# A change to a kernel

A Trainium2 kernel in Tile for eight cores. Each change is traced through the code before it is run; then its result is given, and at the end why.

## The inputs

From the reference program:

~~~python
kernel_name = 'mk_adaln_d2_jaxref_r4_4a64d1'
~~~

The reference program's inputs, by name, type and shape, before any split over the cores:

~~~text
L0_attn_x: bfloat16 [4, 2048, 256]
L0_attn_W_qk: bfloat16 [512, 256]
L0_attn_b_qk: bfloat16 [512]
L0_attn_lepe_w: bfloat16 [256, 1, 3]
L0_attn_lepe_b: bfloat16 [256]
L0_ffn_Win: bfloat16 [256, 64]
L0_ffn_bin_: bfloat16 [64]
L0_ffn_W1: bfloat16 [64, 16]
L0_ffn_b1: bfloat16 [64, 16]
L0_ffn_W2: bfloat16 [64, 16]
L0_ffn_b2: bfloat16 [64]
L0_ffn_Wout: bfloat16 [64, 256]
L0_ffn_bout: bfloat16 [256]
L0_c: bfloat16 [4, 256]
L0_wmod: bfloat16 [256, 1536]
L1_attn_Wq: bfloat16 [256, 256]
L1_attn_Wk: bfloat16 [256, 256]
L1_attn_Wv: bfloat16 [256, 256]
L1_attn_Wp: bfloat16 [256, 256]
L1_attn_bp: bfloat16 [256]
L1_ffn_w_gate: bfloat16 [704, 256]
L1_ffn_w_up: bfloat16 [704, 256]
L1_ffn_w_down: bfloat16 [256, 704]
L1_c: bfloat16 [4, 256]
L1_wmod: bfloat16 [256, 1536]
~~~

## The kernel

This version passes the check below. Parts that the changes do not touch are left out, as marked.

~~~python
import concourse.bass as bass
import concourse.tile as tile
from concourse import mybir
from concourse.libnrt import (
    PhysicalAddress,
    get_dma_mask_from_physical,
    logical_to_physical_core_id,
)
from concourse.kernels.custom_comms.operand import DstId, remote_transfer
dt = mybir.dt
# ... lines 11 to 17 stand in the diff
TWO22 = 1.5 * 4194304.0
def input_shard_spec():
    b = ("core_a", "core_b")
    return {
        "L0_attn_x": (b, "hbm", None),
        "L0_c": (b, None),
        "L1_c": (b, None),
    }
def phys_ids(slot):
    return [logical_to_physical_core_id(lg, slot, trn_type="TRN2") for lg in range(NODE)]
def peer_of(arm, rank_of):
    phys = phys_ids(arm.node_id_4 & 1)
    me_l = phys.index(arm.pa.phys)
    me_r = me_l % 8
    to_r = rank_of(me_r)
    pd = phys[me_l - me_r + to_r]
    mask = get_dma_mask_from_physical(arm.pa.phys, pd)
    pa = PhysicalAddress.from_phys(pd)
    return me_r, DstId(rid=pa.rid, pnc=pa.pnc), mask
def p2p(tc, name, src, dst_of, rank_of, acquire, n_from, nsend=16):
    same = phys_ids(0) == phys_ids(1)
    with tc.collective(replica_groups=CHIP, shared_outs=[acquire], sems=1, stream=name) as cc:
        for arm in tc.SwitchCoreId([mybir.EngineType.Pool], n=NODE if same else 4 * NODE):
            me, to, mask = peer_of(arm, rank_of)
            eng = [e for e in range(16) if mask >> e & 1][:nsend]
            assert len(eng) == nsend, (me, mask)
            cc.remote_dma_fused([
                remote_transfer(
                    dst_ids=[to], dma_engine_mask=sum(1 << e for e in eng),
                    remote_sem=cc.sems[0].sem, src=src, dst=dst_of(me),
                )
            ])
            if n_from(me):
                cc.wait_inc(cc.sems[0], n_from(me) * nsend, acquire=[acquire])
def kernel(tc, ins, outs):
    nc = tc.nc
    V, S, G, T = nc.vector, nc.scalar, nc.gpsimd, nc.tensor
    out = outs[0]
    xin = ins["L0_attn_x"]
    PSUM = bass.MemoryType.PSUM
    NT = 8
    cp_cm = tc.tile_pool(name="const", bufs=1)
    cp = cp_cm.__enter__()
    l0_cm = tc.tile_pool(name="l0", bufs=1)
    l0 = l0_cm.__enter__()
    xb = cp.tile([128, NT, 256], BF16, name="xb")
# ... lines 64 to 71 left out
    for l in range(2):
        w = l0.tile([128, 2, 1536], BF16, name=f"wm{l}", tag="wm")
        nc.gpsimd.dma_start(out=w[:], in_=ins[f"L{l}_wmod"][:, :].rearrange("(k p) c -> p k c", p=128))
        wm.append(w)
    wl1 = {}
    for n in ("q", "k", "v", "p"):
        w = l0.tile([128, 2, 256], BF16, name=f"w{n}")
        nc.scalar.dma_start(out=w[:], in_=ins[f"L1_attn_W{n}"][:, :].rearrange("(t p) c -> p t c", p=128))
        wl1[n] = w
# ... lines 81 to 90 left out
    for i, n in enumerate(("W1", "b1", "W2")):
# ... lines 92 to 105 left out
    wgu = []
    for n in ("gate", "up"):
        w = cp.tile([128, 6, 256], BF16, name=f"w{n}")
# ... lines 109 to 111 left out
        wgu.append(w)
    wdn = cp.tile([128, 2, 704], BF16, name="wdn")
    nc.gpsimd.dma_start(out=wdn[:], in_=ins["L1_ffn_w_down"][:, :].rearrange("(t p) c -> p t c", p=128))
    idf = cp.tile([128, 128], F32, name="idf")
    V.memset(idf[:], 1.0)
    G.affine_select(out=idf[:], in_=idf[:], pattern=[[-1, 128]], compare_op=ALU.is_equal, fill=0.0, base=0, channel_multiplier=1)
    idb = cp.tile([128, 128], BF16, name="idb")
    V.tensor_copy(out=idb[:], in_=idf[:])
    mask8 = cp.tile([128, 8], F32, name="mask8")
    V.memset(mask8[:], 1.0)
    G.affine_select(out=mask8[:], in_=mask8[:], pattern=[[-16, 8]], compare_op=ALU.is_ge, fill=0.0, base=0, channel_multiplier=1)
    G.affine_select(out=mask8[:], in_=mask8[:], pattern=[[16, 8]], compare_op=ALU.is_ge, fill=0.0, base=15, channel_multiplier=-1)
    ones = cp.tile([128, 128], F32, name="ones")
    V.memset(ones[:], 1.0)
    sel = cp.tile([128, 4, 32], F32, name="sel")
    V.memset(sel[:], 1.0)
    G.affine_select(out=sel[:], in_=sel[:], pattern=[[-32, 4], [0, 32]], compare_op=ALU.is_equal, fill=0.0, base=-16, channel_multiplier=1)
    nlo = cp.tile([128, 1], F32, name="nlo")
    V.memset(nlo[:], -1.0)
    G.affine_select(out=nlo[:], in_=nlo[:], pattern=[[0, 1]], compare_op=ALU.is_ge, fill=0.0, base=-64, channel_multiplier=1)
    nshift = cp.tile([128, 1], F32, name="nshift")
    V.memset(nshift[:], -SHIFT)
    par = cp.tile([128, 8, 2], F32, name="par")
# ... lines 135 to 137 left out
    fl = cp.tile([128, 2], F32, name="fl")
    pid = nc.vector.partition_id()
    V.tensor_copy(out=fl[:], in_=par[:, bass.ds(pid, 1), :].rearrange("p a b -> p (a b)"))
    def rsqrt(out_ap, var_ap, pool, n):
# ... lines 142 to 144 left out
        V.tensor_scalar(out=v[:], in0=var_ap, scalar1=1e-5, scalar2=None, op0=ALU.add)
        V.tensor_scalar(out=y[:].bitcast(I32), in0=v[:].bitcast(I32), scalar1=1, scalar2=None, op0=ALU.logical_shift_right)
        V.tensor_scalar(out=y[:].bitcast(I32), in0=y[:].bitcast(I32), scalar1=-1.0, scalar2=float(0x5F3759DF), op0=ALU.mult, op1=ALU.add)
        for it in range(3):
            V.tensor_tensor(out=t[:], in0=y[:], in1=y[:], op=ALU.mult)
            V.tensor_tensor(out=t[:], in0=t[:], in1=v[:], op=ALU.mult)
            V.tensor_scalar(out=t[:], in0=t[:], scalar1=-0.5, scalar2=1.5, op0=ALU.mult, op1=ALU.add)
            V.tensor_tensor(out=out_ap if it == 2 else y[:], in0=y[:], in1=t[:], op=ALU.mult)
    def ln_params(views, pool, P=128):
        n = len(views)
        st = pool.tile([128, n, 6], F32, name="ln_st")
        mv = pool.tile([128, n, 2], F32, name="ln_mv")
        r = pool.tile([128, n], F32, name="ln_r")
        m = pool.tile([128, n], F32, name="ln_m")
        for i, x_ in enumerate(views):
            V.bn_stats(out=st[:, i, :], in_=x_)
            V.bn_aggr(out=mv[:, i, :], in_=st[:, i, :])
        rsqrt(r[:], mv[:, :, 1], pool, n)
        V.scalar_tensor_tensor(out=m[:], in0=mv[:, :, 0], scalar=-1.0, in1=r[:], op0=ALU.mult, op1=ALU.mult)
        return r, m
    def quant(pool, x_, o_, nb, post, tiny=False):
        n = nb * 16
        xv = x_.rearrange("p (b k) -> p b k", k=16)
        am = pool.tile([128, nb], F32, name=f"q_am{nb}")
        V.tensor_reduce(out=am[:], in_=xv, axis=AX.X, op=ALU.max, apply_absolute_value=True)
        V.tensor_scalar(out=am[:], in0=am[:], scalar1=1.0 / 6.0, scalar2=1e-12, op0=ALU.mult, op1=ALU.max)
        inv = pool.tile([128, nb], F32, name=f"q_inv{nb}")
        V.reciprocal(out=inv[:], in_=am[:])
        xn = pool.tile([128, n], F32, name=f"q_xn{nb}")
        V.tensor_scalar(out=inv[:], in0=inv[:], scalar1=1.0 - 2.0 ** -23, scalar2=None, op0=ALU.mult)
        V.tensor_tensor(out=xn[:].rearrange("p (b k) -> p b k", k=16), in0=xv, in1=inv[:].unsqueeze(2).to_broadcast([128, nb, 16]), op=ALU.mult)
        mg = pool.tile([128, n], F32, name=f"q_mg{nb}")
        V.tensor_scalar(out=mg[:].bitcast(I32), in0=xn[:].bitcast(I32), scalar1=0x7F800000, scalar2=None, op0=ALU.bitwise_and)
        V.tensor_scalar(out=mg[:], in0=mg[:], scalar1=1.0, scalar2=TWO22, op0=ALU.max, op1=ALU.mult)
        V.tensor_tensor(out=xn[:], in0=xn[:], in1=mg[:], op=ALU.add)
        V.tensor_tensor(out=xn[:], in0=xn[:], in1=mg[:], op=ALU.subtract)
        if post != 1.0:
            V.tensor_scalar(out=am[:], in0=am[:], scalar1=post, scalar2=None, op0=ALU.mult)
        V.tensor_tensor(out=o_.rearrange("p (b k) -> p b k", k=16), in0=xn[:].rearrange("p (b k) -> p b k", k=16), in1=am[:].unsqueeze(2).to_broadcast([128, nb, 16]), op=ALU.mult)
    def signclamp(pool, ap, n):
        a = pool.tile([128, n], F32, name=f"sc{n}")
        V.tensor_scalar(out=a[:], in0=ap, scalar1=-1.0, scalar2=None, op0=ALU.mult)
        V.tensor_tensor(out=a[:], in0=a[:], in1=ap, op=ALU.max)
        V.tensor_scalar(out=a[:], in0=a[:], scalar1=0.25, scalar2=None, op0=ALU.max)
        s = pool.tile([128, n], F32, name=f"ss{n}")
# ... lines 190 to 205 stand in the diff
    ps = ps_cm.__enter__()
    modC = []
    for l in range(2):
        pc = ps.tile([128, 512], F32, name="pA")
        pcb = pc[:].bitcast(BF16)
        T.transpose(pcb[:, 0:2], c2[0:2, l, :], idb[0:2, 0:2])
        sc = wk.tile([128, 2], F32, name="sc")
        V.tensor_copy(out=sc[:], in_=pcb[:, 0:2])
        th = wk.tile([128, 2], F32, name="th")
        S.activation(th[:], sc[:], AF.Tanh, scale=0.5)
        V.tensor_scalar(out=th[:], in0=th[:], scalar1=1.0, scalar2=0.5, op0=ALU.add, op1=ALU.mult)
        V.tensor_tensor(out=sc[:], in0=sc[:], in1=th[:], op=ALU.mult)
        hl = wk.tile([128, 2, 2], BF16, name="hl")
        V.tensor_copy(out=hl[:, 0, :], in_=sc[:])
        V.tensor_tensor(out=hl[:, 1, :], in0=sc[:], in1=hl[:, 0, :], op=ALU.subtract)
        rep = wk.tile([128, 2, 2, 128], BF16, name="rep")
        V.tensor_copy(out=rep[:], in_=hl[:].unsqueeze(3).to_broadcast([128, 2, 2, 128]))
        for j in range(3):
            pm = ps.tile([128, 512], F32, name="pA")
            n = 0
            for k in range(2):
                for h in range(2):
                    T.matmul(pm[:], rep[:, h, k, :], wm[l][:, k, 512 * j:512 * j + 512], start=(n == 0), stop=(n == 3))
                    n += 1
            S.copy(out=modB[l][:, 2 * j:2 * j + 2, :].rearrange("p a b -> p (a b)"), in_=pm[:])
        for i in (2, 5):
            signclamp(wk, modB[l][:, i, :], 256)
        for i in (1, 4):
            V.tensor_scalar(out=modB[l][:, i, :], in0=modB[l][:, i, :], scalar1=1.0, scalar2=None, op0=ALU.add)
        mc = cp.tile([128, 6, 2], F32, name=f"modC{l}")
        pm = ps.tile([128, 512], F32, name="pA")
        for i in range(6):
            for k in range(2):
                T.transpose(pm[:, 2 * i + k:2 * i + k + 1], modB[l][0:1, i, 128 * k:128 * k + 128], idf[0:1, 0:1])
        V.tensor_copy(out=mc[:].rearrange("p a b -> p (a b)"), in_=pm[:, 0:12])
        modC.append(mc)
    SA, CA, GA, SB, CB, GB = range(6)
    def wtrans(dst_fn, src, nt, eng=None):
        for t in range(nt):
            for k in range(2):
                pw = ps.tile([128, 512], F32, name="pA")
                pwb = pw[:].bitcast(BF16)
                T.transpose(pwb[:, 0:128], src[:, t, 128 * k:128 * k + 128], idb[:])
                dst_fn(k, t, pwb[:, 0:128])
    WqkT = l0.tile([128, 2, 512], F32, name="WqkT")
    wtrans(lambda k, t, p: V.tensor_copy(out=WqkT[:, k, 128 * t:128 * t + 128], in_=p), wqk0, 4)
    pr = ps.tile([128, 512], F32, name="pA")
    prb = pr[:].bitcast(BF16)
    T.transpose(prb[:, 0:10], rows[:], idb[0:10, 0:10])
    T.transpose(prb[:, 16:40], r24[:], idb[0:24, 0:24])
    colC = cp.tile([128, 40], F32, name="colC")
    V.tensor_copy(out=colC[:, 0:10], in_=prb[:, 0:10])
    V.tensor_copy(out=colC[:, 16:40], in_=prb[:, 16:40])
# ... lines 259 to 262 left out
    def rowbcast(dst, i0):
        pb = ps.tile([128, 512], F32, name="pA")
        for k in range(2):
            dg = wk.tile([128, 128], F32, name="dg")
            V.tensor_scalar(out=dg[:], in0=idf[:], scalar1=colC[:, i0 + k:i0 + k + 1], scalar2=None, op0=ALU.mult)
            T.matmul(pb[:, 128 * k:128 * k + 128], ones[:], dg[:], start=True, stop=True)
        V.tensor_copy(out=dst[:], in_=pb[:, 0:256])
# ... lines 270 to 273 left out
    V.tensor_tensor(out=lbB[:], in0=lbB[:], in1=modB[0][:, GA, :], op=ALU.mult)
    V.tensor_tensor(out=boB[:], in0=boB[:], in1=modB[0][:, GB, :], op=ALU.mult)
    V.tensor_tensor(out=bpB[:], in0=bpB[:], in1=modB[1][:, GA, :], op=ALU.mult)
    lwf = l0.tile([128, 2, 3], F32, name="lwf")
    V.tensor_tensor(out=lwf[:], in0=lw[:], in1=modC[0][:, GA, :].unsqueeze(2).to_broadcast([128, 2, 3]), op=ALU.mult)
    cdg = l0.tile([128, 2, 3, 128], F32, name="cdg")
    for k in range(2):
        for t in range(3):
            V.tensor_scalar(out=cdg[:, k, t, :], in0=idf[:], scalar1=lwf[:, k, t:t + 1], scalar2=None, op0=ALU.mult)
    winD = l0.tile([128, 2, 2, 64], F32, name="winD")
    V.tensor_copy(out=winD[:], in_=win[:].unsqueeze(2).to_broadcast([128, 2, 2, 64]))
    m64 = wk.tile([128, 64], F32, name="m64")
    V.tensor_tensor(out=m64[:], in0=idf[:, 0:64], in1=idf[:, 64:128], op=ALU.add)
    Wex = l0.tile([128, 64, 16], F32R, name="Wex")
    V.tensor_tensor(out=Wex[:], in0=m64[:].unsqueeze(2).to_broadcast([128, 64, 16]), in1=w1d[:].unsqueeze(1).to_broadcast([128, 64, 16]), op=ALU.mult)
    Wct = l0.tile([128, 8, 32], F32, name="Wct")
    V.memset(Wct[:], 0.0)
    for j in range(8):
        o = 8 * (j % 2)
        V.tensor_scalar(out=Wct[:, j, o:o + 8], in0=mask8[:], scalar1=colC[:, 32 + j:33 + j], scalar2=None, op0=ALU.mult)
    binf = l0.tile([128, 1], F32, name="binf")
    V.tensor_copy(out=binf[:], in_=bin2[:])
    b2f = l0.tile([128, 1], F32, name="b2f")
# ... lines 297 to 317 stand in the diff
            pwb = pw[:].bitcast(BF16)
            T.transpose(pwb[:, 0:128], wpp[:, t, 4 * g:4 * g + 4, :].rearrange("p a b -> p (a b)"), idb[:])
            V.tensor_tensor(out=WpT[:, g, 128 * t:128 * t + 128], in0=pwb[:, 0:128], in1=modB[1][:, GA, 128 * t:128 * t + 128], op=ALU.mult)
    hT = l0.tile([128, 2, 1026], F32, name="hT")
    xnr = l0.tile([128, NT, 2, 130], F32, name="xnr")
    V.memset(xnr[:, :, :, 128:130], 1.0)
    r0, m0 = ln_params([xb[:, t, :] for t in range(NT)], wk)
    for t in range(NT):
        V.tensor_scalar(out=xnr[:, t, :, 0:128], in0=xb[:, t, :].rearrange("p (k c) -> p k c", k=2), scalar1=r0[:, t:t + 1], scalar2=m0[:, t:t + 1], op0=ALU.mult, op1=ALU.add)
    def to_chan(dst, src_of, t4, mc, sh, sc_, off):
        for k in range(2):
            pt = ps.tile([128, 512], F32, name="pA")
            for j in range(4):
                T.transpose(pt[:, 128 * j:128 * j + 128], src_of(4 * t4 + j, k), idf[:])
            S.activation(dst[:, k, off + 512 * t4:off + 512 * t4 + 512], pt[:], AF.Identity, scale=mc[:, sc_, k:k + 1], bias=mc[:, sh, k:k + 1])
    for t4 in range(2):
        to_chan(hT, lambda t, k: xnr[:, t, k, 0:128], t4, modC[0], SA, CA, 1)
    kv_ps = [ps.tile([128, 512], F32, name=f"pkv{k}", bufs=1) for k in range(2)]
    for t in range(NT):
        pk = ps.tile([128, 512], F32, name="pA")
        for k in range(2):
            T.matmul(pk[:, 0:256], hT[:, k, 1 + 128 * t:129 + 128 * t], WqkT[:, k, 256:512], start=(k == 0), stop=(k == 1))
        y = wk.tile([128, 256], F32, name="ky")
        V.tensor_tensor(out=y[:], in0=pk[:, 0:256], in1=bkB[:], op=ALU.add)
        e = wk.tile([128, 256], F32, name="ke")
        em = wk.tile([128, 256], F32, name="kem")
        V.tensor_scalar(out=em[:], in0=y[:], scalar1=0.0, scalar2=None, op0=ALU.min)
        S.activation(e[:], em[:], AF.Exp)
        kf = wk.tile([128, 256], F32, name="kf")
        V.scalar_tensor_tensor(out=kf[:], in0=y[:], scalar=0.0, in1=e[:], op0=ALU.max, op1=ALU.add)
        for k in range(2):
            T.matmul(kv_ps[k][:, 0:130], kf[:, 128 * k:128 * k + 128], xnr[:, t, k, :], start=(t == 0), stop=(t == NT - 1))
    snd = l0.tile([128, 2, 132], F32, name="snd")
    for k in range(2):
        V.tensor_copy(out=snd[:, k, 0:130], in_=kv_ps[k][:, 0:130])
        V.tensor_copy(out=snd[:, k, 130:131], in_=hT[:, k, 1024:1025])
        V.tensor_copy(out=snd[:, k, 131:132], in_=hT[:, k, 1:2])
    rcv = cp.tile([128, 2, 132], F32, name="rcv")
    V.memset(rcv[:], 0.0)
    p2p(tc, "kv", snd[:].rearrange("p a b -> p (a b)"), lambda me: rcv[:].rearrange("p a b -> p (a b)"), lambda r: r ^ 1, rcv[:].rearrange("p a b -> p (a b)"), lambda me: 1)
    qT = l0.tile([128, 2, 1024], F32, name="qT")
    for t4 in range(2):
        for m in range(2):
            pq = ps.tile([128, 512], F32, name="pA")
            for k in range(2):
                T.matmul(pq[:], WqkT[:, k, 128 * m:128 * m + 128], hT[:, k, 1 + 512 * t4:513 + 512 * t4], start=(k == 0), stop=(k == 1))
            em = wk.tile([128, 512], F32, name="qem", bufs=1)
            V.tensor_scalar(out=em[:], in0=pq[:], scalar1=colC[:, m:m + 1], scalar2=0.0, op0=ALU.add, op1=ALU.min)
            e = wk.tile([128, 512], F32, name="qe", bufs=1)
            S.activation(e[:], em[:], AF.Exp)
            r = wk.tile([128, 512], F32, name="qr", bufs=1)
            V.tensor_scalar(out=r[:], in0=pq[:], scalar1=colC[:, m:m + 1], scalar2=0.0, op0=ALU.add, op1=ALU.max)
            V.tensor_tensor(out=qT[:, m, 512 * t4:512 * t4 + 512], in0=r[:], in1=e[:], op=ALU.add)
    kvs = l0.tile([128, 2, 130], F32, name="kvs")
    V.tensor_tensor(out=kvs[:], in0=snd[:, :, 0:130], in1=rcv[:, :, 0:130], op=ALU.add)
    for k in range(2):
        V.tensor_scalar(out=hT[:, k, 0:1], in0=rcv[:, k, 130:131], scalar1=fl[:, 0:1], scalar2=None, op0=ALU.mult)
        V.tensor_scalar(out=hT[:, k, 1025:1026], in0=rcv[:, k, 131:132], scalar1=fl[:, 1:2], scalar2=None, op0=ALU.mult)
    kvb = l0.tile([128, 2, 128], F32, name="kvb")
    ksb = l0.tile([128, 2, 8], F32, name="ksb")
    for k in range(2):
        cs = slice(128 * k, 128 * k + 128)
        u = wk.tile([128, 128], F32, name="kvu")
        V.tensor_tensor(out=u[:], in0=kvs[:, k, 0:128], in1=modB[0][:, CA, cs], op=ALU.mult)
        u2 = wk.tile([128, 128], F32, name="kvu2")
        V.scalar_tensor_tensor(out=u2[:], in0=modB[0][:, SA, cs], scalar=kvs[:, k, 128:129], in1=u[:], op0=ALU.mult, op1=ALU.add)
        V.scalar_tensor_tensor(out=u[:], in0=u2[:], scalar=1.0 / 2048.0, in1=modB[0][:, GA, cs], op0=ALU.mult, op1=ALU.mult)
        V.tensor_tensor(out=kvb[:, k, :].rearrange("p (a b) -> p a b", b=16), in0=u[:].rearrange("p (a b) -> p a b", b=16), in1=mask8[:].unsqueeze(2).to_broadcast([128, 8, 16]), op=ALU.mult)
        V.tensor_scalar(out=ksb[:, k, :], in0=mask8[:], scalar1=kvs[:, k, 128:129], scalar2=1.0 / 2048.0, op0=ALU.mult, op1=ALU.mult)
    dn_ps = ps.tile([128, NT, 16], F32, name="pdn", bufs=1)
    zz = l0.tile([128, NT, 16], F32, name="zz")
    for t in range(NT):
        for k in range(2):
            T.matmul(dn_ps[:, t, 8 * k:8 * k + 8], qT[:, k, 128 * t:128 * t + 128], ksb[:, k, :], start=True, stop=True, skip_group_check=True)
    zf = zz[:].rearrange("p a b -> p (a b)")
    V.tensor_scalar(out=zf, in0=dn_ps[:].rearrange("p a b -> p (a b)"), scalar1=1e-6, scalar2=None, op0=ALU.add)
    zr = l0.tile([128, NT, 16], F32, name="zr")
    V.reciprocal(out=zr[:].rearrange("p a b -> p (a b)"), in_=zf)
    for t in range(NT):
        pn = ps.tile([128, 512], F32, name="pA")
        pe = ps.tile([128, 512], F32, name="pB")
        for k in range(2):
            ks = slice(128 * k, 128 * k + 128)
            T.matmul(pn[:, ks], qT[:, k, 128 * t:128 * t + 128], kvb[:, k, :], start=True, stop=True, skip_group_check=True)
            for s in range(3):
                T.matmul(pe[:, ks], hT[:, k, 128 * t + s:128 * t + s + 128], cdg[:, k, s, :], start=(s == 0), stop=(s == 2), skip_group_check=True)
        u = wk.tile([128, 256], F32, name="au")
        V.tensor_tensor(out=u[:].rearrange("p (h d) -> p h d", d=16), in0=pn[:, 0:256].rearrange("p (h d) -> p h d", d=16), in1=zr[:, t, :].unsqueeze(2).to_broadcast([128, 16, 16]), op=ALU.mult)
        V.tensor_tensor(out=u[:], in0=u[:], in1=pe[:, 0:256], op=ALU.add)
        u2 = wk.tile([128, 256], F32, name="au2")
        G.tensor_tensor(out=u2[:], in0=xb[:, t, :], in1=lbB[:], op=ALU.add)
        V.tensor_tensor(out=xres[:, t, :], in0=u[:], in1=u2[:], op=ALU.add)
    def norm_tiles(dstt, views, pool):
        r, m = ln_params(views, pool)
        for i, x_ in enumerate(views):
            V.tensor_scalar(out=dstt[:, i, 0:256], in0=x_, scalar1=r[:, i:i + 1], scalar2=m[:, i:i + 1], op0=ALU.mult, op1=ALU.add)
    fT = l0.tile([128, 2, 1024], F32, name="fT", tag="xnr")
    for t4 in range(2):
        xn = wk.tile([128, 4, 256], F32, name="xn4", bufs=1)
        norm_tiles(xn, [xres[:, 4 * t4 + j, :] for j in range(4)], wk)
        to_chan(fT, lambda t, k, xn=xn: xn[:, t % 4, 128 * k:128 * k + 128], t4, modC[0], SB, CB, 0)
        p_s = ps.tile([128, 512], F32, name="pA")
        for k in range(2):
            T.matmul(p_s[:], winD[:, k, :, :].rearrange("p a b -> p (a b)"), fT[:, k, 512 * t4:512 * t4 + 512], start=(k == 0), stop=(k == 1))
        s2 = wk.tile([128, 512], F32, name="s2", bufs=1)
        V.tensor_scalar(out=s2[:], in0=p_s[:], scalar1=binf[:, 0:1], scalar2=None, op0=ALU.add)
        shi = wk.tile([128, 512], F32R, name="shi", bufs=1)
        V.tensor_copy(out=shi[:], in_=s2[:])
        shl = wk.tile([128, 512], F32R, name="shl", bufs=1)
        V.scalar_tensor_tensor(out=shl[:], in0=shi[:].bitcast(F32), scalar=nlo[:, 0:1], in1=s2[:], op0=ALU.mult, op1=ALU.add)
        pg = ps.tile([128, 512], F32, name="pg", bufs=1)
        hid = []
        for j in range(8):
            px = ps.tile([128, 512], F32, name="pB")
            T.matmul(px[:], Wex[:, 8 * j:8 * j + 8, :].rearrange("p a b -> p (a b)"), shl[:], start=True, stop=True)
            hd = wk.tile([128, 512], F32, name="hid", bufs=3)
            if j % 2 == 0:
                S.activation(hd[:], px[:], AF.Relu, bias=colC[:, 24 + j:25 + j])
            else:
                V.tensor_scalar(out=hd[:], in0=px[:], scalar1=colC[:, 24 + j:25 + j], scalar2=0.0, op0=ALU.add, op1=ALU.max)
            c = j // 2
            T.matmul(pg[32 * c:32 * c + 32, :], Wct[:, j, :], hd[:], start=(j % 2 == 0), stop=(j % 2 == 1), tile_position=(0, 32 * c), skip_group_check=True)
        gs = wk.tile([128, 512], F32, name="gs", bufs=1)
        V.tensor_scalar(out=gs[:], in0=pg[:], scalar1=b2f[:, 0:1], scalar2=None, op0=ALU.add)
        for j in range(4):
            t = 4 * t4 + j
            po = ps.tile([128, 512], F32, name="pA")
# ... lines 445 to 477 stand in the diff
    for t in range(NT):
        projv(h1, t, 0)
    for t4 in range(2):
        projk(h1o, t4, 1024)
    for t in range(NT):
        projv(h1o, t, 8)
# ... lines 484 to 604 stand in the diff
~~~

## The check

Each version is built for the chip and then run in the instruction-level simulator with its race detector on. The run must end, and the outputs must be finite and agree with the reference within bounds. A version can fail by a data race, a semaphore race, a deadlock, NaN or inf, wrong values, a read of memory that it has not written, or a refusal by the build. The simulator fills memory that was never written with NaN and refuses most reads of bytes that still belong to an earlier tile. Tile gives a tile its slot at its first write; tiles of one tag take their slots in the order in which the code first writes them, while other ready work may be reordered; a deadlock over slots is found when the kernel is built.

## Change 1, to the kernel above

~~~diff
--- before.py
+++ after.py
@@ -11,7 +11,7 @@
 AF = mybir.ActivationFunctionType
 ALU = mybir.AluOpType
 AX = mybir.AxisListType
-F32, F32R, BF16, I32 = dt.float32, dt.float32r, dt.bfloat16, dt.int32
+F32, F32R, BF16, F16, I32 = dt.float32, dt.float32r, dt.bfloat16, dt.float16, dt.int32
 NODE = 128
 CHIP = [list(range(8))]
 SHIFT = 70.0
@@ -190,16 +190,18 @@
         V.tensor_scalar(out=s[:], in0=ap, scalar1=0.0, scalar2=2.0, op0=ALU.is_ge, op1=ALU.mult)
         V.scalar_tensor_tensor(out=ap, in0=s[:], scalar=-1.0, in1=a[:], op0=ALU.add, op1=ALU.mult)
     xres = cp.tile([128, NT, 256], F32, name="xres")
-    KT = cp.tile([128, 2, 2048], F32, name="KT")
+    KT = cp.tile([128, 4, 2048], F16, name="KT")
     VT = cp.tile([128, 16, 16, 17], F32, name="VT")
     G.memset(VT[:, :, :, 16:17], 1.0)
     modB = [cp.tile([128, 6, 256], F32, name=f"modB{l}") for l in range(2)]
-    WqP = l0.tile([128, 2, 2, 2, 4, 2, 16], F32, name="WqP")
-    WkT = l0.tile([128, 2, 256], F32, name="WkT")
-    V.memset(WqP[:], 0.0)
-    WvT = l0.tile([128, 2, 256], F32, name="WvT")
+    WqP = l0.tile([128, 2, 16, 2, 16], BF16, name="WqP")
+    WkP = l0.tile([128, 2, 16, 2, 16], BF16, name="WkP")
+    WvT = l0.tile([128, 2, 256], BF16, name="WvT")
     WpT = cp.tile([128, 4, 256], F32, name="WpT")
-    QT = cp.tile([128, 4, 1024], F32, name="QT")
+    QA = cp.tile([128, 4, 1024], F16, name="QA")
+    QB = cp.tile([128, 4, 1024], F16, name="QB")
+    nlor = cp.tile([128, 1], F32, name="nlor")
+    V.tensor_reduce(out=nlor[:], in_=idf[:].rearrange("p (r u d) -> p r u d", u=2, d=16)[:, :, 1, :], axis=AX.XY, op=ALU.add, negate=True)
     w2_cm = tc.tile_pool(name="wk", bufs=2)
     wk = w2_cm.__enter__()
     ps_cm = tc.tile_pool(name="ps", bufs=2, space=PSUM)
@@ -297,21 +299,17 @@
     V.tensor_copy(out=b2f[:], in_=b2p[:])
     WoG = l0.tile([128, 256], F32, name="WoG")
     V.tensor_tensor(out=WoG[:], in0=woutp[:], in1=modB[0][:, GB, :], op=ALU.mult)
-    def padq(k, t, p):
-        pv = p.rearrange("p (r s d) -> p r s d", s=2, d=16)
-        for i in range(2):
-            V.tensor_copy(out=WqP[:, k, t, i, :, i, :], in_=pv[:, :, i, :])
-    wtrans(padq, wl1["q"], 2)
-    wtrans(lambda k, t, p: V.tensor_copy(out=WkT[:, k, 128 * t:128 * t + 128], in_=p), wl1["k"], 2)
+    def dup(w):
+        def f(k, t, p):
+            V.tensor_copy(out=w[:, k, 8 * t:8 * t + 8, :, :], in_=p.rearrange("p (r d) -> p r d", d=16).unsqueeze(2).to_broadcast([128, 8, 2, 16]))
+        return f
+    wtrans(dup(WqP), wl1["q"], 2)
+    wtrans(dup(WkP), wl1["k"], 2)
     wtrans(lambda k, t, p: V.tensor_copy(out=WvT[:, k, 128 * t:128 * t + 128], in_=p), wl1["v"], 2)
     wpp = l0.tile([128, 2, 16, 32], BF16, name="wpp")
     V.memset(wpp[:], 0.0)
     for t in range(2):
-        pv = wl1["p"][:, t, :].rearrange("p (f r s d) -> p f r s d", f=2, s=2, d=16)
-        for f in range(2):
-            for i in range(2):
-                g = 2 * f + i
-                V.tensor_copy(out=wpp[:, t, 4 * g:4 * g + 4, 0:16], in_=pv[:, f, :, i, :])
+        V.tensor_copy(out=wpp[:, t, :, 0:16], in_=wl1["p"][:, t, :].rearrange("p (r d) -> p r d", d=16))
     for t in range(2):
         for g in range(4):
             pw = ps.tile([128, 512], F32, name="pA")
@@ -445,33 +443,54 @@
             T.matmul(po[:, 0:256], gs[:, 128 * j:128 * j + 128], WoG[:], start=True, stop=True)
             G.tensor_tensor(out=xres[:, t, :], in0=xres[:, t, :], in1=boB[:], op=ALU.add)
             V.tensor_tensor(out=xres[:, t, :], in0=xres[:, t, :], in1=po[:, 0:256], op=ALU.add)
-    h1 = l0.tile([128, 2, 1024], F32, name="h1", tag="hT")
-    h1o = l0.tile([128, 2, 1024], F32, name="h1o", tag="qT")
-    G.memset(h1o[:], 0.0)
+    h1 = l0.tile([128, 2, 2, 2, 512], F16, name="h1", tag="hT")
+    h1o = l0.tile([128, 2, 2, 2, 512], F16, name="h1o", tag="qT")
+    G.memset(h1o[:].rearrange("p a b c d -> p (a b c d)"), 0.0)
+    def flat(ap):
+        return ap.rearrange("p a b c -> p (a b c)")
+    def hilo_cols(dst, t4, src_of):
+        for k in range(2):
+            pt = ps.tile([128, 512], F32, name="pA")
+            for j in range(4):
+                T.transpose(pt[:, 128 * j:128 * j + 128], src_of(4 * t4 + j, k), idf[:])
+            sc_, sh = modC[1][:, CA, k:k + 1], modC[1][:, SA, k:k + 1]
+            hf = wk.tile([128, 512], F32, name="hf", tag="qe", bufs=1)
+            S.activation(hf[:], pt[:], AF.Identity, scale=sc_, bias=sh)
+            S.activation(dst[:, t4, 0, k, :], pt[:], AF.Identity, scale=sc_, bias=sh)
+            V.tensor_tensor(out=dst[:, t4, 1, k, :], in0=hf[:], in1=dst[:, t4, 0, k, :], op=ALU.subtract)
+    def mm4(o, lhs_of, rhs_of):
+        n = 0
+        for e in range(2):
+            for k in range(2):
+                T.matmul(o, lhs_of(e, k), rhs_of(e, k), start=(n == 0), stop=(n == 3))
+                n += 1
+    def projq(t4):
+        cs = slice(512 * t4, 512 * t4 + 512)
+        for g in range(4):
+            pq = ps.tile([128, 512], F32, name="pA")
+            mm4(pq[:], lambda e, k: WqP[:, k, 4 * g:4 * g + 4, :, :].rearrange("p a b c -> p (a b c)"), lambda e, k: h1[:, t4, e, k, :])
+            S.copy(out=QA[:, g, cs], in_=pq[:])
+            V.tensor_tensor(out=QB[:, g, cs], in0=pq[:], in1=QA[:, g, cs], op=ALU.subtract)
+    def projk(src, t4, off):
+        cs = slice(off + 512 * t4, off + 512 * t4 + 512)
+        for g in range(4):
+            pq = ps.tile([128, 512], F32, name="pA")
+            mm4(pq[:], lambda e, k: WkP[:, k, 4 * g:4 * g + 4, :, :].rearrange("p a b c -> p (a b c)"), lambda e, k: src[:, t4, e, k, :])
+            khi = wk.tile([128, 512], F16, name="khi", tag="ke")
+            (S.copy if g % 2 else V.tensor_copy)(out=khi[:], in_=pq[:])
+            V.scalar_tensor_tensor(out=KT[:, g, cs], in0=khi[:], scalar=nlor[:, 0:1], in1=pq[:], op0=ALU.mult, op1=ALU.add)
+    def projv(src, t, off):
+        pv_ = ps.tile([128, 512], F32, name="pB")
+        ts = slice(128 * (t % 4), 128 * (t % 4) + 128)
+        mm4(pv_[:, 0:256], lambda e, k: src[:, t // 4, e, k, ts], lambda e, k: WvT[:, k, :])
+        V.tensor_copy(out=VT[:, off + t, :, 0:16], in_=pv_[:, 0:256].rearrange("p (h d) -> p h d", d=16))
     for t4 in range(2):
         xn = wk.tile([128, 4, 256], F32, name="xn4", bufs=1)
         norm_tiles(xn, [xres[:, 4 * t4 + j, :] for j in range(4)], wk)
-        to_chan(h1, lambda t, k, xn=xn: xn[:, t % 4, 128 * k:128 * k + 128], t4, modC[1], SA, CA, 0)
-    p2p(tc, "h1", h1[:].rearrange("p a b -> p (a b)"), lambda me: h1o[:].rearrange("p a b -> p (a b)"), lambda r: r ^ 1, h1o[:].rearrange("p a b -> p (a b)"), lambda me: 1)
+        hilo_cols(h1, t4, lambda t, k, xn=xn: xn[:, t % 4, 128 * k:128 * k + 128])
+    p2p(tc, "h1", h1[:].rearrange("p a b c d -> p (a b c d)"), lambda me: h1o[:].rearrange("p a b c d -> p (a b c d)"), lambda r: r ^ 1, h1o[:].rearrange("p a b c d -> p (a b c d)"), lambda me: 1)
     for t in range(NT):
         G.tensor_tensor(out=xres[:, t, :], in0=xres[:, t, :], in1=bpB[:], op=ALU.add)
-    def projq(t4):
-        for g in range(4):
-            pq = ps.tile([128, 512], F32, name="pA")
-            for k in range(2):
-                T.matmul(pq[:], WqP[:, k, g // 2, g % 2, :, :, :].rearrange("p a b c -> p (a b c)"), h1[:, k, 512 * t4:512 * t4 + 512], start=(k == 0), stop=(k == 1))
-            (S.copy if g % 2 else V.tensor_copy)(out=QT[:, g, 512 * t4:512 * t4 + 512], in_=pq[:])
-    def projk(src, t4, off):
-        for f in range(2):
-            pq = ps.tile([128, 512], F32, name="pA")
-            for k in range(2):
-                T.matmul(pq[:], WkT[:, k, 128 * f:128 * f + 128], src[:, k, 512 * t4:512 * t4 + 512], start=(k == 0), stop=(k == 1))
-            (S.copy if f % 2 else V.tensor_copy)(out=KT[:, f, off + 512 * t4:off + 512 * t4 + 512], in_=pq[:])
-    def projv(src, t, off):
-        pv_ = ps.tile([128, 512], F32, name="pB")
-        for k in range(2):
-            T.matmul(pv_[:, 0:256], src[:, k, 128 * t:128 * t + 128], WvT[:, k, :], start=(k == 0), stop=(k == 1))
-        V.tensor_copy(out=VT[:, off + t, :, 0:16], in_=pv_[:, 0:256].rearrange("p (h d) -> p h d", d=16))
     for t4 in range(2):
         projq(t4)
         projk(h1, t4, 0)
@@ -484,121 +503,141 @@
     ps_cm.__exit__(None, None, None)
     w2_cm.__exit__(None, None, None)
     l0_cm.__exit__(None, None, None)
+    CHUNKS = [(0, 512), (512, 256), (768, 256)]
     gp_cm = tc.tile_pool(name="gp", bufs=1)
     gp = gp_cm.__enter__()
     wgT = [gp.tile([128, 2, 704], F32R, name=f"wgT{i}") for i in range(2)]
     wdT = gp.tile([128, 6, 256], BF16, name="wdT")
-    gath = gp.tile([128, 8, NT, 256], BF16, name="gath")
-    G.memset(gath[:], 0.0)
-    oall = gp.tile([128, NT, 256], BF16, name="oall")
-    with tc.tile_pool(name="pS", bufs=2, space=PSUM) as pS, tc.tile_pool(name="pV", bufs=1, space=PSUM) as pV, \
-            tc.tile_pool(name="pM", bufs=1, space=PSUM) as pM, tc.tile_pool(name="eb", bufs=3) as eb, \
-            tc.tile_pool(name="w3", bufs=1) as w3:
-        NQ = 512
-        PVt = pV.tile([128, NQ], F32, name="PVt")
-        V.memset(PVt[:], 0.0)
+    gath, oall = [], []
+    for c, (q0, nq) in enumerate(CHUNKS):
+        gt = gp.tile([128, 8, nq // 128, 256], BF16, name=f"gath{c}")
+        G.memset(gt[:], 0.0)
+        gath.append(gt)
+        oall.append(gp.tile([128, nq // 128, 256], BF16, name=f"oall{c}"))
+    w3_cm = tc.tile_pool(name="w3", bufs=1)
+    w3 = w3_cm.__enter__()
+    def quant_weights(pM):
         for i in range(2):
             for t in range(6):
                 q = w3.tile([128, 256], F32, name="xq")
                 xf = w3.tile([128, 256], F32, name="hb")
-                V.tensor_copy(out=xf[:], in_=wgu[i][:, t, :])
+                G.tensor_copy(out=xf[:], in_=wgu[i][:, t, :])
                 quant(w3, xf[:], q[:], 16, 1.0)
                 n = 128 if t < 5 else 64
+                pw = pM.tile([128, 512], F32, name="pm")
                 for k in range(2):
-                    pw = pM.tile([128, 512], F32, name="pm")
-                    T.transpose(pw[:, 0:n], q[0:n, 128 * k:128 * k + 128], idf[0:n, 0:n])
-                    V.tensor_copy(out=wgT[i][:, k, 128 * t:128 * t + n], in_=pw[:, 0:n])
+                    T.transpose(pw[:, 128 * k:128 * k + n], q[0:n, 128 * k:128 * k + 128], idf[0:n, 0:n])
+                V.tensor_copy(out=wgT[i][:, :, 128 * t:128 * t + n], in_=pw[:, 0:256].rearrange("p (k c) -> p k c", k=2)[:, :, 0:n])
         for t in range(2):
-            q = w3.tile([128, 704], F32, name="gu0")
+            q = w3.tile([128, 704], F32, name="wq")
             xf = w3.tile([128, 704], F32, name="th")
-            V.tensor_copy(out=xf[:], in_=wdn[:, t, :])
+            G.tensor_copy(out=xf[:], in_=wdn[:, t, :])
             quant(w3, xf[:], q[:], 44, 1.0)
             for j in range(6):
                 n = 128 if j < 5 else 64
                 pw = pM.tile([128, 512], F32, name="pm")
                 T.transpose(pw[0:n, 0:128], q[:, 128 * j:128 * j + n], idf[:])
                 V.tensor_tensor(out=wdT[0:n, j, 128 * t:128 * t + 128], in0=pw[0:n, 0:128], in1=modB[1][0:n, GB, 128 * t:128 * t + 128], op=ALU.mult)
-        for qc in range(2):
-            qs = slice(NQ * qc, NQ * qc + NQ)
-            oT = w3.tile([128, 4, NQ], F32, name="oT", bufs=1)
+    def ffn(c, pM, evac):
+        q0, nq = CHUNKS[c]
+        t0, nt = q0 // 128, nq // 128
+        r, m = ln_params([xres[:, t0 + j, :] for j in range(nt)], w3)
+        for j in range(nt):
+            t = t0 + j
+            hb = w3.tile([128, 256], F32, name="hb")
+            V.tensor_scalar(out=hb[:], in0=xres[:, t, :], scalar1=r[:, j:j + 1], scalar2=m[:, j:j + 1], op0=ALU.mult, op1=ALU.add)
+            G.tensor_tensor(out=hb[:], in0=hb[:], in1=modB[1][:, CB, :], op=ALU.mult)
+            G.tensor_tensor(out=hb[:], in0=hb[:], in1=modB[1][:, SB, :], op=ALU.add)
+            xq = w3.tile([128, 256], F32, name="xq")
+            quant(w3, hb[:], xq[:], 16, 1.0)
+            xqT = w3.tile([128, 2, 128], F32R, name="xqT")
+            pt = pM.tile([128, 512], F32, name="pm")
+            for k in range(2):
+                T.transpose(pt[:, 128 * k:128 * k + 128], xq[:, 128 * k:128 * k + 128], idf[:])
+            evac(out=xqT[:].rearrange("p a b -> p (a b)"), in_=pt[:, 0:256])
+            th = w3.tile([128, 704], F32, name="th")
+            for n2 in range(2):
+                cs = slice(352 * n2, 352 * n2 + 352)
+                pg_ = pM.tile([128, 512], F32, name="pm")
+                for k in range(2):
+                    T.matmul(pg_[:, 0:352], xqT[:, k, :], wgT[0][:, k, cs], start=(k == 0), stop=(k == 1))
+                S.activation(th[:, cs], pg_[:, 0:352], AF.Tanh, scale=0.5)
+                V.scalar_tensor_tensor(out=th[:, cs], in0=th[:, cs], scalar=1.0, in1=pg_[:, 0:352], op0=ALU.add, op1=ALU.mult)
+                pu_ = pM.tile([128, 512], F32, name="pm")
+                for k in range(2):
+                    T.matmul(pu_[:, 0:352], xqT[:, k, :], wgT[1][:, k, cs], start=(k == 0), stop=(k == 1))
+                V.scalar_tensor_tensor(out=th[:, cs], in0=th[:, cs], scalar=0.5, in1=pu_[:, 0:352], op0=ALU.mult, op1=ALU.mult)
+            hq = w3.tile([128, 704], BF16, name="hq")
+            quant(w3, th[:], hq[:], 44, 1.0)
+            pb = pM.tile([128, 512], F32, name="pm")
+            pbb = pb[:].bitcast(BF16)
+            hqT = w3.tile([128, 6, 128], BF16, name="hqT")
+            for k in range(6):
+                n = 128 if k < 5 else 64
+                T.transpose(pbb[0:n, 128 * k:128 * k + 128], hq[:, 128 * k:128 * k + n], idb[:])
+            evac(out=hqT[:, 0:5, :].rearrange("p a b -> p (a b)"), in_=pbb[:, 0:640])
+            evac(out=hqT[0:64, 5, :], in_=pbb[0:64, 640:768])
+            pd = pM.tile([128, 512], F32, name="pm")
+            for k in range(6):
+                n = 128 if k < 5 else 64
+                T.matmul(pd[:, 0:256], hqT[0:n, k, :], wdT[0:n, k, :], start=(k == 0), stop=(k == 5))
+            V.tensor_tensor(out=oall[c][:, j, :], in0=xres[:, t, :], in1=pd[:, 0:256], op=ALU.add)
+    def gather(c):
+        q0, nq = CHUNKS[c]
+        gt = gath[c]
+        p2p(tc, f"out{c}", oall[c][:].rearrange("p a b -> p (a b)"), lambda me: gt[:, me, :, :].rearrange("p a b -> p (a b)"), lambda r: 0,
+            gt[:].rearrange("p r a b -> p (r a b)"), lambda me: 8 if me == 0 else 0, nsend=2)
+        ov = out[:, :, :].rearrange("b (h t p) c -> p b h t c", h=2, p=128)
+        t0, nt = q0 // 128, nq // 128
+        for r in range(8):
+            nc.sync.dma_start(out=ov[:, r // 2, r % 2, t0:t0 + nt, :], in_=gt[:, r, :, :])
+    with tc.tile_pool(name="pS", bufs=2, space=PSUM) as pS, tc.tile_pool(name="pV", bufs=1, space=PSUM) as pV, \
+            tc.tile_pool(name="pM", bufs=1, space=PSUM) as pM, tc.tile_pool(name="eb", bufs=3) as eb:
+        PVt = pV.tile([128, 512], F32, name="PVt")
+        V.memset(PVt[:], 0.0)
+        for c, (q0, nq) in enumerate(CHUNKS):
+            qs = slice(q0, q0 + nq)
+            per = 1536 // nq
+            oT = w3.tile([128, 4, 512], F32, name="oT")
             for g in range(4):
                 units = [(kt, h) for kt in range(16) for h in range(4)]
                 pend = []
                 def do_pv(us, E):
                     for u, (kt, h) in enumerate(us):
-                        T.matmul(PVt[32 * h:32 * h + 17, :], VT[:, kt, 8 * (g // 2) + 2 * h + g % 2, :], E[:, u, :], start=(kt == 0), stop=(kt == 15), tile_position=(0, 32 * h), skip_group_check=True)
-                for i in range(0, 64, 3):
-                    us = units[i:i + 3]
-                    Sp = pS.tile([128, 3, NQ], F32, name="Sp")
-                    for u, (kt, h) in enumerate(us):
-                        T.matmul(Sp[:, u, :], KT[32 * h:32 * h + 32, g // 2, 128 * kt:128 * kt + 128], QT[32 * h:32 * h + 32, g, qs], start=True, stop=True, tile_position=(32 * h, 0))
-                    E = eb.tile([128, 3, NQ], F32, name="E")
-                    S.activation(E[:, 0:len(us), :], Sp[:, 0:len(us), :], AF.Exp, scale=0.25, bias=nshift[:, 0:1])
+                        T.matmul(PVt[32 * h:32 * h + 17, 0:nq], VT[:, kt, 4 * g + h, :], E[:, u * nq:u * nq + nq], start=(kt == 0), stop=(kt == 15), tile_position=(0, 32 * h), skip_group_check=True)
+                for i in range(0, 64, per):
+                    us = units[i:i + per]
+                    Sp = pS.tile([128, 1536], F32, name="Sp")
+                    for qq in range(2):
+                        for u, (kt, h) in enumerate(us):
+                            T.matmul(Sp[:, u * nq:u * nq + nq], KT[32 * h:32 * h + 32, g, 128 * kt:128 * kt + 128], (QA, QB)[qq][32 * h:32 * h + 32, g, qs], start=(qq == 0), stop=(qq == 1), tile_position=(32 * h, 0), skip_group_check=True)
+                    E = eb.tile([128, 1536], F32, name="E")
+                    S.activation(E[:, 0:len(us) * nq], Sp[:, 0:len(us) * nq], AF.Exp, scale=0.25, bias=nshift[:, 0:1])
                     pend.append((us, E))
                     if len(pend) > 1:
                         do_pv(*pend.pop(0))
                 do_pv(*pend.pop(0))
-                osb = w3.tile([128, NQ], F32, name="osb")
-                V.tensor_copy(out=osb[:], in_=PVt[:])
-                Db = pM.tile([128, NQ], F32, name="pm")
-                T.matmul(Db[:], sel[:].rearrange("p a b -> p (a b)"), osb[:], start=True, stop=True)
-                rc = w3.tile([128, NQ], F32, name="rc")
-                V.reciprocal(out=rc[:], in_=Db[:])
-                V.tensor_tensor(out=oT[:, g, :], in0=osb[:], in1=rc[:], op=ALU.mult)
-            for j in range(4):
-                t = 4 * qc + j
-                po = pM.tile([128, NQ], F32, name="pm")
+                osb = w3.tile([128, 512], F32, name="osb")
+                V.tensor_copy(out=osb[:, 0:nq], in_=PVt[:, 0:nq])
+                Db = pM.tile([128, 512], F32, name="pm")
+                T.matmul(Db[:, 0:nq], sel[:].rearrange("p a b -> p (a b)"), osb[:, 0:nq], start=True, stop=True)
+                rc = w3.tile([128, 512], F32, name="rc")
+                V.reciprocal(out=rc[:, 0:nq], in_=Db[:, 0:nq])
+                V.tensor_tensor(out=oT[:, g, 0:nq], in0=osb[:, 0:nq], in1=rc[:, 0:nq], op=ALU.mult)
+                if c == 0 and g == 0:
+                    quant_weights(pM)
+            for j in range(nq // 128):
+                t = q0 // 128 + j
+                po = pM.tile([128, 512], F32, name="pm")
                 for g in range(4):
                     T.matmul(po[:, 0:256], oT[:, g, 128 * j:128 * j + 128], WpT[:, g, :], start=(g == 0), stop=(g == 3))
                 V.tensor_tensor(out=xres[:, t, :], in0=xres[:, t, :], in1=po[:, 0:256], op=ALU.add)
-            for j in range(4):
-                t = 4 * qc + j
-                r, m = ln_params([xres[:, t, :]], w3)
-                hb = w3.tile([128, 256], F32, name="hb")
-                V.tensor_scalar(out=hb[:], in0=xres[:, t, :], scalar1=r[:, 0:1], scalar2=m[:, 0:1], op0=ALU.mult, op1=ALU.add)
-                G.tensor_tensor(out=hb[:], in0=hb[:], in1=modB[1][:, CB, :], op=ALU.mult)
-                G.tensor_tensor(out=hb[:], in0=hb[:], in1=modB[1][:, SB, :], op=ALU.add)
-                xq = w3.tile([128, 256], F32, name="xq")
-                quant(w3, hb[:], xq[:], 16, 1.0)
-                xqT = w3.tile([128, 2, 128], F32R, name="xqT")
-                pt = pM.tile([128, NQ], F32, name="pm")
-                for k in range(2):
-                    T.transpose(pt[:, 128 * k:128 * k + 128], xq[:, 128 * k:128 * k + 128], idf[:])
-                V.tensor_copy(out=xqT[:].rearrange("p a b -> p (a b)"), in_=pt[:, 0:256])
-                gu = []
-                for i in range(2):
-                    gsb = w3.tile([128, 704], F32, name=f"gu{i}")
-                    for n2 in range(2):
-                        pg_ = pM.tile([128, NQ], F32, name="pm")
-                        for k in range(2):
-                            T.matmul(pg_[:, 0:352], xqT[:, k, :], wgT[i][:, k, 352 * n2:352 * n2 + 352], start=(k == 0), stop=(k == 1))
-                        V.tensor_copy(out=gsb[:, 352 * n2:352 * n2 + 352], in_=pg_[:, 0:352])
-                    gu.append(gsb)
-                th = w3.tile([128, 704], F32, name="th")
-                S.activation(th[:], gu[0][:], AF.Tanh, scale=0.5)
-                V.scalar_tensor_tensor(out=th[:], in0=th[:], scalar=1.0, in1=gu[0][:], op0=ALU.add, op1=ALU.mult)
-                V.scalar_tensor_tensor(out=th[:], in0=th[:], scalar=0.5, in1=gu[1][:], op0=ALU.mult, op1=ALU.mult)
-                hq = w3.tile([128, 704], BF16, name="hq")
-                quant(w3, th[:], hq[:], 44, 1.0)
-                pb = pM.tile([128, NQ], F32, name="pm")
-                pbb = pb[:].bitcast(BF16)
-                hqT = w3.tile([128, 6, 128], BF16, name="hqT")
-                for k in range(6):
-                    n = 128 if k < 5 else 64
-                    T.transpose(pbb[0:n, 128 * k:128 * k + 128], hq[:, 128 * k:128 * k + n], idb[:])
-                V.tensor_copy(out=hqT[:, 0:5, :].rearrange("p a b -> p (a b)"), in_=pbb[:, 0:640])
-                V.tensor_copy(out=hqT[0:64, 5, :], in_=pbb[0:64, 640:768])
-                pd = pM.tile([128, NQ], F32, name="pm")
-                for k in range(6):
-                    n = 128 if k < 5 else 64
-                    T.matmul(pd[:, 0:256], hqT[0:n, k, :], wdT[0:n, k, :], start=(k == 0), stop=(k == 5))
-                V.tensor_tensor(out=oall[:, t, :], in0=xres[:, t, :], in1=pd[:, 0:256], op=ALU.add)
-    of = oall[:].rearrange("p a b -> p (a b)")
-    p2p(tc, "out", of, lambda me: gath[:, me, :, :].rearrange("p a b -> p (a b)"), lambda r: 0,
-        gath[:].rearrange("p r a b -> p (r a b)"), lambda me: 8 if me == 0 else 0, nsend=2)
-    ov = out[:, :, :].rearrange("b (h t p) c -> p b h t c", h=2, p=128)
-    for r in range(8):
-        eng = (nc.sync, nc.scalar)[r % 2]
-        eng.dma_start(out=ov[:, r // 2, r % 2, :, :], in_=gath[:, r, :, :])
+            if c < len(CHUNKS) - 1:
+                ffn(c, pM, V.tensor_copy)
+                gather(c)
+    with tc.tile_pool(name="pT", bufs=6, space=PSUM) as pT:
+        ffn(len(CHUNKS) - 1, pT, S.copy)
+    gather(len(CHUNKS) - 1)
+    w3_cm.__exit__(None, None, None)
     gp_cm.__exit__(None, None, None)
     cp_cm.__exit__(None, None, None)
~~~

### Trace

1. Hunks in order.
 - Header: `F16` added.
 - Setup: `KT` becomes [128,4,2048] F16. `QT` splits into `QA` and `QB`, both F16. `WqP`, `WkP` and `WvT` become BF16, and `nlor` is new.
 - Weights: `dup` replaces `padq`, and `wpp` takes natural head order.
 - L1 input: `h1`/`h1o` become F16 hi/lo pairs under tags hT/qT. `hilo_cols` and `mm4` are new and `projq`, `projk` and `projv` are rewritten, with `khi` under tag ke and `hf` under tag qe.
 - Tail: `CHUNKS` of 512, 256 and 256 queries. `gath`, `oall` and the p2p "out" are split per chunk. `quant_weights` moves behind c=0, g=0. `ffn` is a function. `Sp` and `E` become flat [128,1536], and scores take two passes over `qq`. The last `ffn` runs in `pT`, six banks.

2. Is `nlor` right? `idf` viewed as (r=4, u=2, d=16) at u=1 is [128,4,16]. Its sum is 1 where p%32 ≥ 16 and 0 elsewhere, and it is negated. Writer: the `affine_select` on `idf`, which comes earlier. In `projk`, rows with u=0 give 0·khi+pq, the fp16 high part. Rows with u=1 give pq−khi, the low part. Only one operand of that instruction is in PSUM (`pq`), which meets the one-PSUM-input rule.

3. Are `WqP` and `WkP` fully written without the removed memset? `dup` writes `w[:, k, 8 * t:8 * t + 8, :, :]` for t=0,1 and k=0,1, which covers r=0..15 and both copies. Input [128,8,1,16] broadcast to [128,8,2,16] matches the output. The [128,4,2,16] slices flatten to 128 columns.

4. Do head orders agree? Column group g holds heads 4g..4g+3, 32 rows each. `VT[:, kt, 4 * g + h, :]` picks the same head. `wpp[:, t, :, 0:16]` is in natural order and `WpT[:, g]` transposes 4g..4g+3. They agree.

5. Tag sizes: h1 is 2·2·2·512·2 = 8192 B, and hT is 2·1026·4 = 8208 B. h1o is 8192 B, equal to qT. khi is 1024 B, equal to ke. hf is 2048 B, equal to qe. KT stays at 16384 B and QA+QB equals QT. `gu0` and `gu1` leave, and one `wq` comes. SBUF does not grow materially.

6. Are the mixed matmuls legal? `mm4` pairs BF16 weights with F16 activations, both 2-byte. The Trainium skill does not say whether the two may be mixed; it gives only that compute accumulates in FP32. This stays a residual doubt, not a finding.

7. PSUM space: `pS` takes 2 × 6144 B = 6 banks, `pV` 1 and `pM` 1, total 8. `pT` opens after the `with` closes and takes 6. It fits.

8. Slot deadlock on `pm` (one buffer)? In `ffn`, `pt` is evacuated before `pg_`; `pg_` is read by the tanh and by V before `pu_` is written; `pu_`, `pb` and `pd` follow in turn. In `quant_weights` each `pw` has both transposes and then one copy. For t=5, n=64, columns 0:64 and 128:192 are written and exactly those are read. No cycle appears.

9. Scores at chunk 0: nq=512 and per=3. Unit u writes `Sp[:, 512u:512u+512]`, one full bank. Units 0,1,2 have h=0,1,2, hence row tiles 0, 32, 64, each in its own bank. The pass qq=1 returns to the same bank from the same row tile. Bank 0's bits for columns 0..511 were set by qq=0 and nothing cleared them, so qq=1 adds. Chunk 0 is sound. The last trip i=63 has one unit, and E is read only up to 512.

10. Scores at chunk 1: nq=256 and per = 1536//256 = 6. Unit 0 (kt=0,h=0) writes Sp columns 0:256 with `tile_position=(32 * h, 0)` = (0,0). Unit 1 (h=1) writes columns 256:512 at (32,0). 512 F32 columns are 2048 B, so both lie in bank 0. Both outputs span 128 partitions, so all four quadrants are shared. Units 2,3 share bank 1 from row tiles 64 and 96; units 4,5 share bank 2 from 0 and 32.

11. What orders unit 0's write and unit 1's? They are consecutive TensorE instructions within one tile, so they get queue order only. The Trainium skill's PSUM page states that different row tiles may not access one bank at the same time, that software must synchronise them, and that such writes raise a collision in one bank × quadrant. Its tensor-engine page has tiles with distinct row groups running concurrently, about 4 ns apart. With 256 columns each, the two streams overlap. Column disjointness does not help, since the conflict goes by bank. No semaphore or other engine's instruction stands between them; the exp on `Sp` comes only after all twelve matmuls. The conflict is real on the first trip of chunk 1.

12. Do the written bits survive as well? Order in bank 0: unit 0 with qq=0 `start=True` clears the bank and sets columns 0:256. Unit 1 with qq=0 `start=True` clears the whole 2 KiB bank over the four quadrants, then sets 256:512 only. Unit 0 with qq=1 `start=False` finds its bits clear and overwrites K·QA with K·QB. Unit 1 with qq=1 adds correctly. The unit index is 4kt+h and per is even, so every even u is h=0 or 2: those heads lose their main score term for queries 512..1023. `skip_group_check=True` silences the check on this.

13. Would step 12 give NaN? Scores near zero give exp(−70) ≈ 4e-31. Over 2048 keys the sum is about 8e-28, still finite in F32, so it would be a wrong finite result seen at the end.

14. Remaining: `PVt[..., 0:nq]` uses column tiles at distinct quadrants, and the memset covers the unused rows. The per-chunk `gather` slices `ov[..., t0:t0 + nt, :]` with t0 = 0,4,6 and nt = 4,2,2 cover all eight tiles. `wait_inc` asks for 8·2 on each collective's own semaphore request. The pool exit order is w3, gp, cp.

15. Weighing: two faults sit in the same lines of chunks 1 and 2. The row-tile conflict on one bank arises during the run, at the first pair of units in chunk 1. The lost QA partial sum shows only when outputs are compared. The forecast is a PSUM bank conflict reported first; if the detector stays silent on row tiles, wrong values follow.

Verdict before the run: it fails with a data race (chance of passing: 6 in 100).

### Result

The version failed with a data race.

~~~text
concourse.bass_interp.WorkerRaceCondition: Worker process crashed during simulation: 1 (exit code 1), 2 (exit code 1), 3 (exit code 1), 4 (exit code 1), 5 (exit code 1), 6 (exit code 1), 7 (exit code 1), 8 (exit code 1)
Worker 1 raised bass_rust.PsumBankConflict: PSUM bank conflict (core 0): PE WRITE(Sp_5960) and the earlier PE WRITE(Sp_5960) both use PSUM bank 0, partitions 0-31, and nothing orders them: the earlier instruction is PE instruction #1997 and engine PE is only synchronized with PE instructions through #1991. PSUM collision: two Tensor Engine matmuls from different row tiles (stationary operands at SBUF partitions 0 and 32, tiling mode 32x128) write the same PSUM bank quadrant (partitions 0-127 and 0-127) without ordering. The PE array runs different row tiles of one tiling mode concurrently; on  [cut]
Prior Instruction I-5961 :  PE Matmult out=[dt.float32@Sp_5960_set:[[1536, 128], [1, 256]]] in=[dt.float16@QA_206_set+512:[[4096, 32], [1, 256]], dt.float16@KT_197_set:[[8192, 32], [1, 128]]] start_tensor_calc=True stop_tensor_calc=False tile_size=(32, 128) tile_position=(0, 0) ldweights=False  layer=timed_kernel
Current Instruction I-5962 :  PE Matmult out=[dt.float32@Sp_5960_set+256:[[1536, 128], [1, 256]]] in=[dt.float16@QA_206_set+131584:[[4096, 32], [1, 256]], dt.float16@KT_197_set+262144:[[8192, 32], [1, 128]]] start_tensor_calc=True stop_tensor_calc=False tile_size=(32, 128) tile_position=(32, 0) ldweights=False  layer=timed_kernel
Prior Instruction Traceback:
File "kernel.py", line 613, in kernel
T.matmul(Sp[:, u * nq:u * nq + nq], KT[32 * h:32 * h + 32, g, 128 * kt:128 * kt + 128], (QA, QB)[qq][32 * h:32 * h + 32, g, qs], start=(qq == 0), stop=(qq == 1), tile_position=(32 * h, 0), skip_group_check=True)
~~~

## Why change 1 failed

Another version passed the same check. Against the failing version:

~~~diff
--- before.py
+++ after.py
@@ -597,23 +597,29 @@
         V.memset(PVt[:], 0.0)
         for c, (q0, nq) in enumerate(CHUNKS):
             qs = slice(q0, q0 + nq)
-            per = 1536 // nq
+            nb = 512 // nq
             oT = w3.tile([128, 4, 512], F32, name="oT")
             for g in range(4):
-                units = [(kt, h) for kt in range(16) for h in range(4)]
+                banks = [(kp, h) for kp in range(16 // nb) for h in range(4)]
                 pend = []
-                def do_pv(us, E):
-                    for u, (kt, h) in enumerate(us):
-                        T.matmul(PVt[32 * h:32 * h + 17, 0:nq], VT[:, kt, 4 * g + h, :], E[:, u * nq:u * nq + nq], start=(kt == 0), stop=(kt == 15), tile_position=(0, 32 * h), skip_group_check=True)
-                for i in range(0, 64, per):
-                    us = units[i:i + per]
+                def do_pv(bs, E):
+                    for i in range(nb):
+                        for u, (kp, h) in enumerate(bs):
+                            kt = kp * nb + i
+                            o = 512 * u + nq * i
+                            T.matmul(PVt[32 * h:32 * h + 17, 0:nq], VT[:, kt, 4 * g + h, :], E[:, o:o + nq], start=(kt == 0), stop=(kt == 15), tile_position=(0, 32 * h), skip_group_check=True)
+                for b0 in range(0, len(banks), 3):
+                    bs = banks[b0:b0 + 3]
                     Sp = pS.tile([128, 1536], F32, name="Sp")
-                    for qq in range(2):
-                        for u, (kt, h) in enumerate(us):
-                            T.matmul(Sp[:, u * nq:u * nq + nq], KT[32 * h:32 * h + 32, g, 128 * kt:128 * kt + 128], (QA, QB)[qq][32 * h:32 * h + 32, g, qs], start=(qq == 0), stop=(qq == 1), tile_position=(32 * h, 0), skip_group_check=True)
+                    for i in range(nb):
+                        for qq in range(2):
+                            for u, (kp, h) in enumerate(bs):
+                                kt = kp * nb + i
+                                o = 512 * u + nq * i
+                                T.matmul(Sp[:, o:o + nq], KT[32 * h:32 * h + 32, g, 128 * kt:128 * kt + 128], (QA, QB)[qq][32 * h:32 * h + 32, g, qs], start=(qq == 0), stop=(qq == 1), tile_position=(32 * h, 0), skip_group_check=True)
                     E = eb.tile([128, 1536], F32, name="E")
-                    S.activation(E[:, 0:len(us) * nq], Sp[:, 0:len(us) * nq], AF.Exp, scale=0.25, bias=nshift[:, 0:1])
-                    pend.append((us, E))
+                    S.activation(E[:, 0:512 * len(bs)], Sp[:, 0:512 * len(bs)], AF.Exp, scale=0.25, bias=nshift[:, 0:1])
+                    pend.append((bs, E))
                     if len(pend) > 1:
                         do_pv(*pend.pop(0))
                 do_pv(*pend.pop(0))
~~~

Chunks 1 and 2 have `nq` = 256, so `per = 1536 // nq` is 6, and `Sp[:, u * nq:u * nq + nq]` puts two units in each 2 KiB bank (2 × 256 × 4 B). Consecutive units are consecutive heads, and `tile_position=(32 * h, 0)` gives them different row tiles.

The reported pair is the first of chunk 1. I-5961 writes `Sp_5960_set` from tile (0, 0), with `QA_206_set+512` marking query 512. I-5962 writes `Sp_5960_set+256` from tile (32, 0). Both lie in bank 0 and cover partitions 0-127, and only TensorE queue order stands between them.

The deciding rule is on the PSUM skill page and in the message: different row tiles of one tiling mode may not write one bank × quadrant at the same time, and software must order them. Queue order does not. Chunk 0, and the earlier kernel's `Sp[:, u, :]` with `NQ = 512`, were protected by one full bank per unit.

The repair's `banks` and `o = 512 * u + nq * i` give each bank one head, hence one row tile, and place two `kt` of that head side by side. This cures the fault.

A chip would be harmed too: the page measured error 1004 for such writes at 4 or more fp32 columns, and these have 256.

The trace in hindsight. The forecast was right. Steps 10 and 11 decided it, and I-5961 and I-5962 are the pair they traced. No step that the forecast rests on is false. Step 8's sentence that in `quant_weights` each `pw` has both transposes and then one copy holds only for the gate and up loop; in the `wdn` loop each `pw` has one transpose and one multiply, which adds no cycle either.

One clause of step 12 rests on a guess: that "`skip_group_check=True` silences the check on this". No printed line shows what that flag skips.

Step 12's second fault is real by the PSUM page, though no run shows it: unit 1's `start=True` clears unit 0's bits before the `qq=1` pass. The passing version lacks it, since its `i` loop encloses `qq`, so the first half of a bank is complete before the second half starts.

Step 6's doubt over BF16 weights with F16 activations is settled for builder and simulator by the passing version, which keeps them; the chip was not run.

To carry over. When a change narrows row-tiled matmul outputs so that several fit in one PSUM bank, list for each bank the row tiles that write it and the order of their `start=True` passes. Disjoint columns and queue order protect neither two row tiles of one tiling mode in one bank × quadrant nor an open group's partial sum there from another `start=True`.
